# A change to a kernel

A Trainium2 kernel in raw Bass for eight cores. Each change is traced through the code before it is run; then its result is given, and at the end why.

## The inputs

From the reference program:

~~~python
kernel_name = 'mk_adj_resnorm_d2_adj_r2_c2de1d'
~~~

The reference program's inputs, by name, type and shape, before any split over the cores:

~~~text
x: float32 [128, 64, 512]
adj: float32 [64, 64]
L0_gnn_W_lang: float32 [512, 512]
L0_gnn_W_grav: float32 [512, 512]
L0_gnn_W_V: float32 [512, 512]
L0_gnn_W_O: float32 [512, 512]
L0_gnn_gate_logit: float32 []
L0_gnn_log_sigma: float32 []
L1_gnn_bias: float32 [512]
~~~

## The kernel

This version passes the check below. Parts that the changes do not touch are left out, as marked.

~~~python
from contextlib import ExitStack
import concourse.bass as bass
from concourse import mybir
CORES = 8
GRAPHS, NODES, DIM = 128, 64, 512
PART = 128
TOKENS = GRAPHS * NODES // CORES
BLOCK = 512
NB = TOKENS // BLOCK
TPB = BLOCK // PART
TILES = TOKENS // PART
DC = DIM // PART
# ... lines 13 to 18 left out
LANG, GRAV = 0, 1
Z_FILLS = 2 * DC
M_FILL = NB * Z_FILLS
Y_FILL = M_FILL + DC
# ... lines 23 to 31 left out
def build(nc, x, xT, w_langT, w_gravT, w_v, w_oT, small, bias, out):
# ... lines 33 to 36 left out
    with ExitStack() as ctx:
        def sb(name, shape, dt=fp32):
            return ctx.enter_context(nc.sbuf_tensor(name, shape, dt))
        def sem(name):
            return ctx.enter_context(nc.semaphore(name))
        stage = [sb(f"stage{n}", [PART, DC, DIM]) for n in range(4)]
        lang_raw, hT_raw0, grav_raw, hT_raw1 = stage
        v_raw, o_raw = lang_raw, hT_raw0
        x_in = [grav_raw, hT_raw1]
        o_blk = [v_raw, o_raw]
        def split_pair(name):
            return sb(f"{name}_hi", [PART, DC, DIM], fp32r), sb(f"{name}_lo", [PART, DC, DIM], fp32r)
        lang_hi, lang_lo = split_pair("lang")
        grav_hi, grav_lo = split_pair("grav")
        v_hi, v_lo = split_pair("v")
        o_hi, o_lo = split_pair("o")
        hT_split = [split_pair(f"hT{b}") for b in range(NB)]
        hT_hi, hT_lo = [p[0] for p in hT_split], [p[1] for p in hT_split]
        M_hi, M_lo = lang_hi, lang_lo
        zT = sb("zT", [PART, DC, 2, 2, BLOCK], fp32r)
        y_hi = [zT[:, t // 2, t % 2, 0, :] for t in range(TILES)]
        y_lo = [zT[:, t // 2, t % 2, 1, :] for t in range(TILES)]
        h1_hi = [(v_hi, v_lo)[t // TPB][:, t % TPB, :] for t in range(TILES)]
# ... lines 60 to 63 left out
        S = [sb(f"S{w}", [PART, TPB, NODES]) for w in range(2)]
# ... lines 65 to 79 left out
        adj2 = sb("adj2", [PART, NODES])
        mask = sb("mask", [PART, NODES])
        bias_b = sb("bias_b", [PART, DIM])
        gain = sb("gain", [PART, 2])
        wtmp = sb("wtmp", [PART, 4])
        neg_c = sb("neg_c", [PART, 1])
        scale = [sb(f"scale{w}", [PART, TPB]) for w in range(2)]
        sq_max = sb("sq_max", [PART, TPB])
        deg = [sb(f"deg{w}", [PART, TPB]) for w in range(2)]
        minus_half = sb("minus_half", [PART, TPB])
        st = [sb(f"st{n}", [PART, TILES, 6]) for n in range(2)]
        mv = [sb(f"mv{n}", [PART, TILES, 2]) for n in range(2)]
        var_e = [sb(f"var_e{n}", [PART, TILES]) for n in range(2)]
        neg_m = [sb(f"neg_m{n}", [PART, TILES]) for n in range(2)]
        rstd = [sb(f"rstd{n}", [PART, TILES]) for n in range(2)]
        shift = sb("shift", [PART, TILES])
        ring = [ctx.enter_context(nc.psum_tensor(f"ring{b}", [PART, BLOCK], fp32)) for b in range(4)]
        gram = [ctx.enter_context(nc.psum_tensor(f"gram{w}", [PART, TPB, 2, PART], fp32)) for w in range(2)]
        gram_bank = [gram[w][:, 2 * p:2 * p + 2, :, :].rearrange("p t l n -> p (t l n)")
                     for w in range(2) for p in range(2)]
# ... lines 100 to 114 stand in the diff
        v_loaded = [sem(f"v_loaded{c}") for c in range(DC)]
        o_loaded = [sem(f"o_loaded{c}") for c in range(DC)]
        small_loaded = sem("small_loaded")
        bias_loaded = sem("bias_loaded")
        x_loaded = [sem(f"x_loaded{b}") for b in range(NB)]
        out_stored = sem("out_stored")
        lang_hi_ready = sem("lang_hi_ready")
        split_hi = sem("split_hi")
        split_lo = sem("split_lo")
        split_lo_pool = sem("split_lo_pool")
        exps_ready = sem("exps_ready")
        dve_setup = sem("dve_setup")
        pool_setup = sem("pool_setup")
        filled = sem("filled")
        taken_hi = sem("taken_hi")
        taken_lo = sem("taken_lo")
        gram_filled = sem("gram_filled")
        lang_step = sem("lang_step")
        grav_step = sem("grav_step")
        k_step = sem("k_step")
# ... lines 135 to 158 left out
        LANG_HT0, GRAV_SPLIT = 2 * DC + 1, 3 * DC
        HI_GRAV, HI_HT1 = 2 * DC, 3 * DC
        HT0_HI = (1, 3, 4, 5)
        GRAV_HI = (2, 6, 7, 8)
        HT0_LO = (2, 5, 7, 9)
        GRAV_LO = (3, 10, 11, 12)
        NEG_C_DONE, SCALARS_DONE = 2, 4
        POOL_CONSTANTS, MASK_DONE, W1_DONE = 3, 6, 8
        def z_number(b, w, j):
            return b * Z_FILLS + w * DC + j
        def gram_number(b, w):
            return 2 * b + w
        def lang_at(b, name):
            return len(LANG_STEPS) * b + LANG_STEPS.index(name) + 1
        def grav_at(b, name):
            return len(GRAV_STEPS) * b + GRAV_STEPS.index(name) + 1
        def k_at(b, name):
            return len(K_STEPS) * b + K_STEPS.index(name) + 1
        def low_square(q, m):
            dst = KT[q * SQUARE:(q + 1) * SQUARE, :, m * SQUARE:(m + 1) * SQUARE]
            src = K_turned[m * SQUARE:(m + 1) * SQUARE, :, q % 2 * SQUARE:(q % 2 + 1) * SQUARE]
            return dst, src
        def scale_square(w, q, m):
            dst = scale_cols[w][q * SQUARE:(q + 1) * SQUARE, :, m % 2 * SQUARE:(m % 2 + 1) * SQUARE]
            return dst, scale_turned[w][m * SQUARE:(m + 1) * SQUARE, :, :]
        block = ctx.enter_context(nc.Block())
        @block.sync
        def _(sp):
            def load_first(c):
                sp.dma_start(lang_raw[:, c, :], w_langT[c * PART:(c + 1) * PART, :]).then_inc(lang_loaded[c], 16)
# ... lines 189 to 195 stand in the diff
            load_first(3)
            load_grav(1)
            load_grav(2)
            load_grav(3)
            sp.dma_start(small_in[:, :], small).then_inc(small_loaded, 16)
            for c in range(DC):
                sp.dma_start(hT_raw1[:, c, :], xT[1, c]).then_inc(hT1_loaded[c], 16)
            sp.wait_ge(split_lo, LANG_HT0)
            for c in range(DC):
                sp.dma_start(v_raw[:, c, :], w_v[c * PART:(c + 1) * PART, :]).then_inc(v_loaded[c], 16)
                sp.dma_start(o_raw[:, c, :], w_oT[c * PART:(c + 1) * PART, :]).then_inc(o_loaded[c], 16)
            sp.wait_ge(split_lo, GRAV_SPLIT)
            sp.dma_start(x_in[0][:, :, :], x_blk[0]).then_inc(x_loaded[0], 16)
            sp.dma_start(bias_b[:, :], bias.to_broadcast([PART, DIM])).then_inc(bias_loaded, 16)
            sp.wait_ge(split_lo_pool, DC)
            sp.dma_start(x_in[1][:, :, :], x_blk[1]).then_inc(x_loaded[1], 16)
            for t in range(TILES):
                if t in STORED_BY_ACT:
                    continue
                if t in OUT_ON_DVE:
                    sp.wait_ge(out_ready_dve, OUT_ON_DVE.index(t) + 1)
                else:
                    sp.wait_ge(out_ready, OUT_ON_ACT.index(t) + 1)
                sp.dma_start(out_tile[t], o[t]).then_inc(out_stored, 16)
            sp.wait_ge(out_stored, 16 * TILES)
        @block.tensor
        def _(pe):
            def three_pass(dst, terms, done):
                last = None
                for n, (a_hi, a_lo, b_hi, b_lo) in enumerate(terms):
                    pe.matmul(dst, a_hi, b_hi, start=n == 0, stop=False)
                    pe.matmul(dst, a_hi, b_lo, start=False, stop=False)
                    last = pe.matmul(dst, a_lo, b_hi, start=False, stop=n == len(terms) - 1)
                last.then_inc(done, 1)
# ... lines 230 to 239 stand in the diff
                    if b == 1 and w == 0 and j == 0:
                        pe.wait_ge(split_lo_pool, k + 1)
                    pe.matmul(fill_bank(n), w_hi[:, k, sl], hT_hi[b][:, k, :], start=k == 0, stop=False)
                    pe.matmul(fill_bank(n), w_hi[:, k, sl], hT_lo[b][:, k, :], start=False, stop=False)
# ... lines 244 to 251 stand in the diff
                    pe.wait_ge(grav_step, grav_at(b - 1, "WHOLE"))
                for k in range(DC):
                    pe.wait_ge(taken_lo, z_number(b, w, k) + 1)
                    for t in range(TPB):
                        sl = slice(t * PART, (t + 1) * PART)
                        last = pe.matmul(gram[w][:, t, :, :], zT[:, k, w, 0, sl], zT[:, k, w, :, sl],
                                         start=k == 0 and t % 2 == 0, stop=k == DC - 1, skip_group_check=True)
                last.then_inc(gram_filled, 1)
            def m_fill(i):
                n = M_FILL + i
                pe.wait_ge(taken_lo, n - DC + 1)
                if i == 0:
                    pe.wait_ge(split_lo_pool, 3 * DC)
                sl = slice(i * PART, (i + 1) * PART)
                three_pass(fill_bank(n), [(v_hi[:, k, sl], v_lo[:, k, sl], o_hi[:, k, :], o_lo[:, k, :])
                                          for k in range(DC)], filled)
            def y_fill(t):
                n = Y_FILL + t
                if t >= 2:
                    pe.wait_ge(taken_lo, n - 1)
                b, sl = t // TPB, slice(t % TPB * PART, (t % TPB + 1) * PART)
                for c in range(DC):
                    if t == 0:
                        pe.wait_ge(taken_lo, M_FILL + max(c + 1, 2))
                    pe.matmul(fill_bank(n), hT_hi[b][:, c, sl], M_hi[:, c, :], start=c == 0, stop=False)
                    pe.matmul(fill_bank(n), hT_hi[b][:, c, sl], M_lo[:, c, :], start=False, stop=False)
                    last = pe.matmul(fill_bank(n), hT_lo[b][:, c, sl], M_hi[:, c, :], start=False, stop=c == DC - 1)
                last.then_inc(filled, 1)
            def attend(t):
# ... lines 281 to 288 left out
                    return
                pe.wait_ge(kt_lo_ready, b + 1)
                pe.wait_ge(taken_lo, Y_FILL + t + 1)
                pe.matmul(dst, KT_hi[b][:, c, :], y_hi[t], start=False, stop=False, skip_group_check=True)
                pe.matmul(dst, KT_hi[b][:, c, :], y_lo[t], start=False, stop=False, skip_group_check=True)
                pe.matmul(dst, KT_lo[b][:, c, :], y_hi[t], start=False, stop=True, skip_group_check=True)\
                    .then_inc(attend_filled, 1)
            def mix(t):
                dst = mix_bank[t]
                pe.wait_ge(bias_seeded, t + 1)
                if t in WHOLE_TILES:
                    pe.wait_ge(w1_hi_ready, t + 1)
                    pe.wait_ge(h1_hi_ready, t + 1)
                    pe.matmul(dst, W1_whole[:, WHOLE_TILES.index(t), :], o[t], start=False, stop=True,
                              skip_group_check=True).then_inc(mix_filled, 1)
                    return
                pe.wait_ge(w1_lo_ready, t + 1)
                pe.wait_ge(h1_lo_ready, t + 1)
                pe.matmul(dst, W1_hi[:, t, :], h1_hi[t], start=False, stop=False, skip_group_check=True)
                pe.matmul(dst, W1_lo[:, t, :], h1_hi[t], start=False, stop=False, skip_group_check=True)
# ... lines 309 to 342 stand in the diff
            z_fill(1, LANG, 1)
            z_fill(1, LANG, 2)
            z_fill(1, LANG, 3)
            z_fill(1, GRAV, 0)
            gram_fill(1, LANG)
            z_fill(1, GRAV, 1)
            z_fill(1, GRAV, 2)
            z_fill(1, GRAV, 3)
            m_fill(0)
            gram_fill(1, GRAV)
            m_fill(1)
            m_fill(2)
            m_fill(3)
            y_fill(0)
            y_fill(1)
            attend(0)
            y_fill(2)
            attend(1)
            y_fill(3)
            attend(2)
# ... lines 363 to 380 left out
        def _(act):
            def split(raw, hi, c, loaded):
                act.wait_ge(loaded, 16)
                act.activation(hi[:, c, :], raw[:, c, :], ACT.Copy).then_inc(split_hi, 1)
            def take(n, dst):
                act.wait_ge(filled, n + 1)
                act.activation(dst, fill_bank(n), ACT.Copy).then_inc(taken_hi, 1)
            def take_z(b, w, j):
                if b > 0 and j == 0:
                    act.wait_ge(gram_filled, gram_number(b - 1, w) + 1)
                take(z_number(b, w, j), zT[:, j, w, 0, :])
            def take_m(i):
                take(M_FILL + i, M_hi[:, i, :])
            def take_y(t):
                if t == 0:
                    act.wait_ge(gram_filled, 2 * NB)
                take(Y_FILL + t, o[t] if t in WHOLE_TILES else y_hi[t])
            def scale_squares(b, w):
                if w == LANG:
                    act.wait_ge(lang_step, lang_at(b, "TURNED"))
                else:
                    act.wait_ge(grav_step, grav_at(b, "TURNED"))
                for q in range(QUADRANTS):
                    dst, src = scale_square(w, q, q)
                    act.activation(dst, src, ACT.Copy).then_inc(scale_own[w], 1)
# ... lines 406 to 421 left out
            def seed_x(t):
                if t % TPB == 0:
                    act.wait_ge(x_loaded[t // TPB], 16)
                if t < 2:
                    act.wait_ge(taken_lo, M_FILL + DC - 2 + t + 1)
                else:
                    act.wait_ge(h1_lo_ready, t - 1)
                act.activation(attend_bank[t % 2], x_tile[t], ACT.Copy).then_inc(x_seeded, 1)
            def seed_bias(t):
                if t == 0:
                    act.wait_ge(bias_loaded, 16)
                    act.wait_ge(lang_step, lang_at(1, "WHOLE"))
                elif t == 2:
                    act.wait_ge(grav_step, grav_at(1, "WHOLE"))
                elif t in (4, 5) and t + 2 not in WHOLE_TILES:
                    act.wait_ge(taken_lo, Y_FILL + t + 3)
                elif t in (4, 5):
                    act.wait_ge(taken_hi, Y_FILL + t + 3)
                elif t >= 6:
                    act.wait_ge(out_ready, OUT_ON_ACT.index(t - 6) + 1)
                act.activation(mix_bank[t], bias_b[:, :], ACT.Copy).then_inc(bias_seeded, 1)
            def h1_high(t):
                dst = o[t] if t in WHOLE_TILES else h1_hi[t]
                act.wait_ge(negated[0], t + 1)
                act.activation(dst, attend_bank[t % 2], ACT.Identity, bias=neg_m[0][:, t:t + 1])\
                    .then_inc(h1_hi_ready, 1)
# ... lines 448 to 452 left out
                act.activation(dst, W1[:, :], ACT.Copy, scale=rstd[0][:, t:t + 1]).then_inc(w1_hi_ready, 1)
            def out_tile_norm(t):
                act.wait_ge(shifted, t + 1)
                act.activation(o[t], mix_bank[t], ACT.Identity, bias=shift[:, t:t + 1],
                               scale=rstd[1][:, t:t + 1]).then_inc(out_ready, 1)
            def store_tile(t):
                act.wait_ge(out_ready, OUT_ON_ACT.index(t) + 1)
                act.dma_start(out_tile[t], o[t]).then_inc(out_stored, 16)
            def gate_exponentials():
                act.wait_ge(small_loaded, 16)
                act.activation(wtmp[:, 0:1], gate_in, ACT.Exp, scale=-1.0).then_inc(exps_ready, 1)
                act.activation(wtmp[:, 1:2], sigma_in, ACT.Exp, scale=-2.0).then_inc(exps_ready, 1)
            split(hT_raw0, hT_hi[0], 0, hT0_loaded[0])
            split(grav_raw, grav_hi, 0, grav_loaded[0])
            split(hT_raw0, hT_hi[0], 1, hT0_loaded[1])
            split(hT_raw0, hT_hi[0], 2, hT0_loaded[2])
            split(hT_raw0, hT_hi[0], 3, hT0_loaded[3])
            split(grav_raw, grav_hi, 1, grav_loaded[1])
            split(grav_raw, grav_hi, 2, grav_loaded[2])
            gate_exponentials()
# ... lines 473 to 508 stand in the diff
            seed_bias(1)
            take_m(1)
            take_m(2)
            seed_bias(2)
            seed_bias(3)
# ... lines 514 to 522 stand in the diff
            w1_high(0)
            take_y(2)
            seed_x(2)
            h1_high(1)
            take_y(3)
# ... lines 528 to 535 stand in the diff
            h1_high(3)
            take_y(5)
# ... lines 538 to 547 stand in the diff
            out_tile_norm(1)
            seed_x(7)
            take_y(7)
            seed_bias(5)
            seed_bias(6)
            h1_high(6)
            w1_high(6)
            seed_bias(7)
            h1_high(7)
            w1_high(7)
            out_tile_norm(2)
            out_tile_norm(3)
            out_tile_norm(4)
            out_tile_norm(5)
            out_tile_norm(6)
            store_tile(6)
        @block.vector
        def _(dve):
# ... lines 566 to 573 stand in the diff
                dve.wait_ge(split_hi, n)
                dve.tensor_tensor(lo[:, c, :], raw[:, c, :], hi[:, c, :].bitcast(fp32), ALU.subtract)\
                    .then_inc(split_lo, 1)
            def take(n, hi, lo):
                dve.wait_ge(taken_hi, n + 1)
                dve.tensor_tensor(lo, fill_bank(n), hi.bitcast(fp32), ALU.subtract).then_inc(taken_lo, 1)
            def take_z(b, w, j):
                take(z_number(b, w, j), zT[:, j, w, 0, :], zT[:, j, w, 1, :])
            def take_m(i):
                take(M_FILL + i, M_hi[:, i, :], M_lo[:, i, :])
            def take_y(t):
                take(Y_FILL + t, y_hi[t], y_lo[t])
            def gate_and_width():
                dve.wait_ge(exps_ready, 2)
                dve.tensor_scalar(wtmp[:, 2:3], wtmp[:, 0:1], 1.0, None, ALU.add).then_inc(dve_setup, 1)
                dve.tensor_scalar(neg_c[:, :], wtmp[:, 1:2], -0.5, None, ALU.mult).then_inc(dve_setup, 1)
                dve.wait_ge(dve_setup, 1)
                dve.reciprocal(gain[:, 0:1], wtmp[:, 2:3]).then_inc(dve_setup, 1)
                dve.wait_ge(dve_setup, 3)
# ... lines 593 to 599 left out
            def turn_gram(b, w):
                dve.wait_ge(gram_filled, gram_number(b, w) + 1)
                for g in range(2):
                    rows = slice(g * NODES, (g + 1) * NODES)
                    dve.transpose(turned[w][rows, :, :], gram[w][rows, :, 1, rows]).then_inc(step[w], 1)
            def sum_gram(b, w):
                dve.wait_ge(step[w], at[w](b, "TURN_B"))
                for q in range(QUADRANTS):
                    g, rows = q // 2, slice(q * SQUARE, (q + 1) * SQUARE)
                    for c in range(2):
                        mirror = slice((2 * g + c) * SQUARE, (2 * g + c + 1) * SQUARE)
                        cols, turned_cols = slice(c * SQUARE, (c + 1) * SQUARE), slice(
# ... lines 612 to 614 left out
            def whole_gram(b, w):
                dve.wait_ge(step[w], at[w](b, "SUM"))
                for g in range(2):
                    rows = slice(g * NODES, (g + 1) * NODES)
                    dve.tensor_tensor(S[w][rows, :, :], gram[w][rows, :, 1, rows], S[w][rows, :, :], ALU.add)\
                        .then_inc(step[w], 1)
            def diagonal(b, w):
                if b == 0:
                    dve.wait_ge(small_loaded, 16)
                dve.wait_ge(step[w], at[w](b, "WHOLE"))
                dve.tensor_tensor(D[w][:, :, :], S[w][:, :, :], eye_b, ALU.mult).then_inc(step[w], 1)
            def squares(b, w):
                dve.wait_ge(step[w], at[w](b, "DIAG"))
                dve.reduce_sum(scale[w][:, :], D[w][:, :, :], AX.X).then_inc(step[w], 1)
# ... lines 629 to 631 left out
            def column_factors(b, w):
                dve.wait_ge(step[w], at[w](b, "TURNED"))
                for q in range(QUADRANTS):
                    dst, src = scale_square(w, q, q ^ 1)
                    dve.tensor_copy(dst, src).then_inc(scale_off[w], 1)
# ... lines 637 to 639 left out
            def lang_squares_max(b):
                dve.wait_ge(lang_step, lang_at(b, "SQ"))
                dve.tensor_scalar(sq_max[:, :], scale[LANG][:, :], EPS * EPS, None, ALU.max).then_inc(lang_step, 1)
            def lang_positive(b):
                if b == 0:
                    dve.wait_ge(pool_setup, MASK_DONE)
                dve.wait_ge(lang_step, lang_at(b, "DIAG"))
                dve.scalar_tensor_tensor(S[LANG][:, :, :], S[LANG][:, :, :], 0.0, mask_t, ALU.max, ALU.mult)\
                    .then_inc(lang_step, 1)
            def lang_turn_norms(b):
                dve.wait_ge(rnorm_ready, b + 1)
                turn_scale(b, LANG)
# ... lines 652 to 663 left out
            def grav_rows(b):
                dve.scalar_tensor_tensor(S[GRAV][:, :, :], S[GRAV][:, :, :], -2.0, over_cols(scale[GRAV]),
                                         ALU.mult, ALU.add).then_inc(grav_step, 1)
# ... lines 667 to 689 left out
            def scale_kernel(b, w):
                dve.wait_ge(step[w], at[w](b, "FACTOR"))
                dve.tensor_tensor(S[w][:, :, :], S[w][:, :, :], over_cols(deg[w]), ALU.mult).then_inc(step[w], 1)
# ... lines 693 to 696 left out
            def turn_weights(b):
                dve.wait_ge(k_step, k_at(b, "K_SUM"))
                if b > 0:
                    dve.wait_ge(kt_diag, QUADRANTS * b)
                dve.transpose(K_turned[:, :, :], K[:, :, :]).then_inc(k_step, 1)
# ... lines 702 to 708 left out
            def kt_low(b):
                dve.wait_ge(kt_hi_ready, b + 1)
                dve.tensor_tensor(KT_lo[b][:, :, :], KT[:, :, :], KT_hi[b][:, :, :].bitcast(fp32), ALU.subtract)\
                    .then_inc(kt_lo_ready, 1)
            def residual_sums(t):
                dve.wait_ge(attend_filled, t + 1)
                dve.bn_stats(st[0][:, t, :], attend_bank[t % 2]).then_inc(sums[0], 1)
# ... lines 716 to 718 left out
            def mean_variance(n, t):
                dve.wait_ge(sums[n], t + 1)
                dve.bn_aggr(mv[n][:, t, :], st[n][:, t, :]).then_inc(moments[n], 1)
            def negate_mean(n, t):
                dve.wait_ge(moments[n], t + 1)
                dve.tensor_scalar(neg_m[n][:, t:t + 1], mv[n][:, t, 0:1], -1.0, None, ALU.mult)\
                    .then_inc(negated[n], 1)
            def guard_variance(n, t):
                dve.wait_ge(moments[n], t + 1)
                dve.tensor_scalar(var_e[n][:, t:t + 1], mv[n][:, t, 1:2], LN_EPS, None, ALU.add)\
                    .then_inc(guarded[n], 1)
            def h1_low(t):
                dve.wait_ge(h1_hi_ready, t + 1)
                dve.scalar_tensor_tensor(h1_lo[t], attend_bank[t % 2], neg_m[0][:, t:t + 1], h1_hi[t].bitcast(fp32),
                                         ALU.add, ALU.subtract).then_inc(h1_lo_ready, 1)
            def w1_low(t):
                dve.wait_ge(w1_hi_ready, t + 1)
                dve.scalar_tensor_tensor(W1_lo[:, t, :], W1[:, :], rstd[0][:, t:t + 1], W1_hi[:, t, :].bitcast(fp32),
                                         ALU.mult, ALU.subtract).then_inc(w1_lo_ready, 1)
            def out_tile_norm(t):
# ... lines 739 to 747 stand in the diff
            split(hT_raw0, hT_hi[0], hT_lo[0], 1, HT0_HI[1])
            lang_high(2)
            lang_low(2)
            split(hT_raw0, hT_hi[0], hT_lo[0], 2, HT0_HI[2])
            lang_high(3)
            lang_low(3)
            split(hT_raw0, hT_hi[0], hT_lo[0], 3, HT0_HI[3])
            split(grav_raw, grav_hi, grav_lo, 1, GRAV_HI[1])
            split(grav_raw, grav_hi, grav_lo, 2, GRAV_HI[2])
            gate_and_width()
            split(grav_raw, grav_hi, grav_lo, 3, GRAV_HI[3])
            take_z(0, LANG, 0)
            take_z(0, LANG, 1)
            take_z(0, LANG, 2)
# ... lines 762 to 795 stand in the diff
            degrees_max(0, GRAV)
            degrees_inverse(0, LANG)
            degrees_inverse(0, GRAV)
            row_factors(0, LANG)
            row_factors(0, GRAV)
            scale_kernel(0, LANG)
# ... lines 802 to 853 stand in the diff
            residual_sums(1)
# ... lines 855 to 876 stand in the diff
            mean_variance(1, 0)
            mix_sums(1)
            h1_low(3)
            take_y(5)
            w1_low(3)
            residual_sums(4)
            mean_variance(0, 4)
            negate_mean(0, 4)
            guard_variance(0, 4)
            guard_variance(1, 0)
# ... lines 887 to 892 stand in the diff
            mean_variance(0, 5)
# ... lines 894 to 900 stand in the diff
            h1_low(5)
            w1_low(5)
            mean_variance(1, 3)
            negate_mean(1, 2)
            guard_variance(1, 3)
            negate_mean(1, 3)
            residual_sums(6)
            mean_variance(0, 6)
            guard_variance(0, 6)
            negate_mean(0, 6)
            mix_sums(4)
            residual_sums(7)
            mean_variance(0, 7)
            guard_variance(0, 7)
# ... lines 915 to 922 stand in the diff
            mean_variance(1, 6)
            negate_mean(1, 5)
            guard_variance(1, 6)
            negate_mean(1, 6)
            mix_sums(7)
            mean_variance(1, 7)
            guard_variance(1, 7)
            out_tile_norm(7)
        @block.gpsimd
        def _(pool):
            def split(raw, hi, lo, c, n):
                pool.wait_ge(split_hi, n + 1)
                pool.tensor_tensor(lo[:, c, :], raw[:, c, :], hi[:, c, :].bitcast(fp32), ALU.subtract)\
                    .then_inc(split_lo_pool, 1)
            def masks_and_mix_weights():
                pool.wait_ge(pool_setup, POOL_CONSTANTS)
                pool.wait_ge(small_loaded, 16)
                pool.tensor_tensor(mask[:, :], adj_in, eye, ALU.mult).then_inc(pool_setup, 1)
                pool.tensor_tensor(adj2[:, :], adj_in, adj_in, ALU.mult).then_inc(pool_setup, 1)
                pool.wait_ge(pool_setup, POOL_CONSTANTS + 2)
                pool.tensor_tensor(mask[:, :], adj_in, mask[:, :], ALU.subtract).then_inc(pool_setup, 1)
                for g in range(2):
                    rows = slice(g * NODES, (g + 1) * NODES)
# ... lines 946 to 951 left out
            def inverse_deviation(n, t):
                sl = slice(t, t + 1)
                pool.wait_ge(guarded[n], t + 1)
                pool.tensor_tensor(rstd[n][:, sl], var_e[n][:, sl], minus_half[:, 0:1], ALU.pow)\
                    .then_inc(ln_step[n], 1)
            def out_shift(t):
                sl = slice(t, t + 1)
                pool.wait_ge(negated[1], t + 1)
                pool.wait_ge(ln_step[1], t + 1)
                pool.tensor_tensor(shift[:, sl], neg_m[1][:, sl], rstd[1][:, sl], ALU.mult).then_inc(shifted, 1)
# ... lines 962 to 965 left out
            split(hT_raw1, hT_hi[1], hT_lo[1], 0, HI_GRAV + 0)
            split(hT_raw1, hT_hi[1], hT_lo[1], 1, HI_GRAV + 1)
            split(hT_raw1, hT_hi[1], hT_lo[1], 2, HI_GRAV + 2)
            split(hT_raw1, hT_hi[1], hT_lo[1], 3, HI_GRAV + 3)
            split(v_raw, v_hi, v_lo, 0, HI_HT1 + 0)
            split(o_raw, o_hi, o_lo, 0, HI_HT1 + 1)
            split(v_raw, v_hi, v_lo, 1, HI_HT1 + 2)
            split(o_raw, o_hi, o_lo, 1, HI_HT1 + 3)
            split(v_raw, v_hi, v_lo, 2, HI_HT1 + 4)
            split(o_raw, o_hi, o_lo, 2, HI_HT1 + 5)
            split(v_raw, v_hi, v_lo, 3, HI_HT1 + 6)
            split(o_raw, o_hi, o_lo, 3, HI_HT1 + 7)
            inverse_norms(0)
            inverse_norms(1)
            inverse_deviation(0, 0)
            inverse_deviation(0, 1)
            inverse_deviation(0, 2)
            inverse_deviation(0, 3)
            inverse_deviation(0, 4)
# ... lines 985 to 992 stand in the diff
            out_shift(3)
# ... lines 994 to 1001 stand in the diff
            inverse_deviation(1, 7)
def kernel(x, adj, L0_gnn_W_lang, L0_gnn_W_grav, L0_gnn_W_V, L0_gnn_W_O, L0_gnn_gate_logit,
           L0_gnn_log_sigma, L1_gnn_bias):
    import numpy as np
    import concourse.bacc as bacc
    from concourse.bass_utils import run_bass_kernel_spmd
    x = np.ascontiguousarray(x).reshape(CORES, TOKENS, DIM)
    xT = np.ascontiguousarray(x.reshape(CORES, NB, BLOCK, DC, PART).transpose(0, 1, 3, 4, 2))
    two = PART // NODES
    scalars = [np.full((PART, 1), np.asarray(v).reshape(()), dtype=np.float32)
               for v in (L0_gnn_gate_logit, L0_gnn_log_sigma)]
    shared = {
        "w_langT": np.ascontiguousarray(np.asarray(L0_gnn_W_lang).T),
        "w_gravT": np.ascontiguousarray(np.asarray(L0_gnn_W_grav).T),
        "w_v": np.ascontiguousarray(L0_gnn_W_V),
        "w_oT": np.ascontiguousarray(np.asarray(L0_gnn_W_O).T),
        "small": np.concatenate([np.tile(np.eye(NODES, dtype=np.float32), (two, 1)), np.tile(np.asarray(adj), (two, 1)),
                                 *scalars], axis=1),
        "bias": np.ascontiguousarray(L1_gnn_bias).reshape(1, DIM),
    }
    arrays = [{"x": x[c], "xT": xT[c], **shared} for c in range(CORES)]
# ... lines 1023 to 1025 left out
    aps["out"] = nc.dram_tensor("out", (TOKENS, DIM), mybir.dt.float32, kind="ExternalOutput").ap()
    build(nc, **aps)
    res = run_bass_kernel_spmd(nc, arrays, core_ids=list(range(CORES)))
    return np.concatenate([res.results[c]["out"] for c in range(CORES)]).reshape(GRAPHS, NODES, DIM)
~~~

## The check

Each version is built for the chip and then run in the instruction-level simulator with its race detector on. The run must end, and the outputs must be finite and agree with the reference within bounds. A version can fail by a data race, a semaphore race, a deadlock, NaN or inf, wrong values, a read of memory that it has not written, or a refusal by the build. The simulator fills memory that was never written with NaN and refuses most reads of bytes that still belong to an earlier tile.

## Change 1, to the kernel above

~~~diff
--- before.py
+++ after.py
@@ -100,15 +100,16 @@
         mix_bank = gram_bank + [ring[0][:, :], ring[1][:, :]] + gram_bank[:2]
         attend_bank = [ring[2][:, :], ring[3][:, :]]
         def fill_bank(n):
-            if n in (DC, DC + 1):
-                return gram_bank[2 + n - DC]
+            if DC <= n < Z_FILLS:
+                return gram_bank[n - DC]
             if n >= Y_FILL:
                 return ring[(n - Y_FILL) % 2][:, :]
             return ring[n % 4][:, :]
         def bank_before(n):
-            earlier = [m for m in range(n) if m not in (DC, DC + 1) and m % 4 == n % 4]
+            earlier = [m for m in range(n) if not DC <= m < Z_FILLS and m % 4 == n % 4]
             return earlier[-1]
-        lang_loaded = [sem(f"lang_loaded{c}") for c in range(DC)]
+        lang_loaded_half = [sem(f"lang_loaded_half{h}") for h in range(2)]
+        lang_loaded = [None] + [sem(f"lang_loaded{c}") for c in range(1, DC)]
         hT0_loaded = [sem(f"hT0_loaded{c}") for c in range(DC)]
         grav_loaded = [sem(f"grav_loaded{c}") for c in range(DC)]
         hT1_loaded = [sem(f"hT1_loaded{c}") for c in range(DC)]
@@ -189,7 +190,11 @@
                 sp.dma_start(hT_raw0[:, c, :], xT[0, c]).then_inc(hT0_loaded[c], 16)
             def load_grav(c):
                 sp.dma_start(grav_raw[:, c, :], w_gravT[c * PART:(c + 1) * PART, :]).then_inc(grav_loaded[c], 16)
-            load_first(0)
+            half = DIM // 2
+            sp.dma_start(hT_raw0[:, 0, :], xT[0, 0]).then_inc(hT0_loaded[0], 16)
+            for h in range(2):
+                sp.dma_start(lang_raw[:, 0, h * half:(h + 1) * half], w_langT[0:PART, h * half:(h + 1) * half])\
+                    .then_inc(lang_loaded_half[h], 16)
             load_grav(0)
             load_first(1)
             load_first(2)
@@ -230,10 +235,10 @@
             def z_fill(b, w, j):
                 n = z_number(b, w, j)
                 w_hi, w_lo = ((lang_hi, lang_lo), (grav_hi, grav_lo))[w]
-                if n not in (DC, DC + 1):
+                if b > 0:
                     pe.wait_ge(taken_lo, bank_before(n) + 1)
                 sl = slice(j * PART, (j + 1) * PART)
-                begun = n in (DC, DC + 1)
+                begun = b == 0
                 for k in range(1 if begun else 0, DC):
                     if b == 0 and j == 0:
                         pe.wait_ge(split_lo, GRAV_LO[k])
@@ -244,8 +249,8 @@
                     last = pe.matmul(fill_bank(n), w_lo[:, k, sl], hT_hi[b][:, k, :], start=False, stop=k == DC - 1)
                 last.then_inc(filled, 1)
             def gram_fill(b, w):
-                if b == 0 and w == GRAV:
-                    pe.wait_ge(taken_lo, DC + 2)
+                if b == 0:
+                    pe.wait_ge(taken_lo, DC + 2 * (w + 1))
                 if b > 0 and w == LANG:
                     pe.wait_ge(lang_step, lang_at(b - 1, "WHOLE"))
                 if b > 0 and w == GRAV:
@@ -309,34 +314,45 @@
                 pe.matmul(dst, W1_hi[:, t, :], h1_lo[t], start=False, stop=True, skip_group_check=True)\
                     .then_inc(mix_filled, 1)
             def first_z():
-                for k in range(DC):
-                    pe.wait_ge(lang_hi_ready, k + 1)
+                def column(j):
+                    return slice(j * PART, (j + 1) * PART)
+                pe.wait_ge(split_hi, HT0_HI[0])
+                for h in range(2):
+                    pe.wait_ge(lang_hi_ready, h + 1)
+                    for j in (2 * h, 2 * h + 1):
+                        pe.matmul(fill_bank(j), lang_hi[:, 0, column(j)], hT_hi[0][:, 0, :], start=True, stop=False)
+                    pe.wait_ge(split_lo, 1)
+                    for j in (2 * h, 2 * h + 1):
+                        pe.matmul(fill_bank(j), lang_hi[:, 0, column(j)], hT_lo[0][:, 0, :], start=False, stop=False)
+                pe.wait_ge(split_lo, 2)
+                for j in range(DC):
+                    pe.matmul(fill_bank(j), lang_lo[:, 0, column(j)], hT_hi[0][:, 0, :], start=False, stop=False)
+                pe.wait_ge(split_lo, GRAV_LO[0])
+                for j in range(DC):
+                    bank = fill_bank(z_number(0, GRAV, j))
+                    pe.matmul(bank, grav_hi[:, 0, column(j)], hT_hi[0][:, 0, :], start=True, stop=False)
+                    pe.matmul(bank, grav_hi[:, 0, column(j)], hT_lo[0][:, 0, :], start=False, stop=False)
+                    pe.matmul(bank, grav_lo[:, 0, column(j)], hT_hi[0][:, 0, :], start=False, stop=False)
+                for k in range(1, DC):
+                    pe.wait_ge(lang_hi_ready, k + 2)
                     pe.wait_ge(split_hi, HT0_HI[k])
                     for j in range(DC):
-                        sl = slice(j * PART, (j + 1) * PART)
-                        pe.matmul(fill_bank(j), lang_hi[:, k, sl], hT_hi[0][:, k, :], start=k == 0, stop=False)
+                        pe.matmul(fill_bank(j), lang_hi[:, k, column(j)], hT_hi[0][:, k, :], start=False, stop=False)
                     pe.wait_ge(split_lo, HT0_LO[k])
                     for j in range(DC):
-                        sl = slice(j * PART, (j + 1) * PART)
-                        pe.matmul(fill_bank(j), lang_hi[:, k, sl], hT_lo[0][:, k, :], start=False, stop=False)
-                        last = pe.matmul(fill_bank(j), lang_lo[:, k, sl], hT_hi[0][:, k, :], start=False, stop=k == DC - 1)
+                        pe.matmul(fill_bank(j), lang_hi[:, k, column(j)], hT_lo[0][:, k, :], start=False, stop=False)
+                        last = pe.matmul(fill_bank(j), lang_lo[:, k, column(j)], hT_hi[0][:, k, :], start=False,
+                                         stop=k == DC - 1)
                         if k == DC - 1:
                             last.then_inc(filled, 1)
-                    if k == 0:
-                        pe.wait_ge(split_lo, GRAV_LO[0])
-                        for j in range(2):
-                            bank, sl = fill_bank(z_number(0, GRAV, j)), slice(j * PART, (j + 1) * PART)
-                            pe.matmul(bank, grav_hi[:, 0, sl], hT_hi[0][:, 0, :], start=True, stop=False)
-                            pe.matmul(bank, grav_hi[:, 0, sl], hT_lo[0][:, 0, :], start=False, stop=False)
-                            pe.matmul(bank, grav_lo[:, 0, sl], hT_hi[0][:, 0, :], start=False, stop=False)
             pe.wait_ge(pool_setup, 1)
             for n in range(WARM_UP):
                 pe.matmul(ring[0][:, 0:PART], KT[:, 0, :], KT[:, 0, :], start=True, stop=True)
             first_z()
             z_fill(0, GRAV, 0)
             z_fill(0, GRAV, 1)
+            z_fill(0, GRAV, 2)
             gram_fill(0, LANG)
-            z_fill(0, GRAV, 2)
             z_fill(0, GRAV, 3)
             z_fill(1, LANG, 0)
             gram_fill(0, GRAV)
@@ -473,36 +489,36 @@
             split(grav_raw, grav_hi, 3, grav_loaded[3])
             split(hT_raw1, hT_hi[1], 0, hT1_loaded[0])
             split(hT_raw1, hT_hi[1], 1, hT1_loaded[1])
+            split(hT_raw1, hT_hi[1], 2, hT1_loaded[2])
             take_z(0, LANG, 0)
             take_z(0, LANG, 1)
             take_z(0, LANG, 2)
             take_z(0, LANG, 3)
-            split(hT_raw1, hT_hi[1], 2, hT1_loaded[2])
             split(hT_raw1, hT_hi[1], 3, hT1_loaded[3])
+            split(v_raw, v_hi, 0, v_loaded[0])
             take_z(0, GRAV, 0)
-            split(v_raw, v_hi, 0, v_loaded[0])
             split(o_raw, o_hi, 0, o_loaded[0])
+            split(v_raw, v_hi, 1, v_loaded[1])
             take_z(0, GRAV, 1)
-            split(v_raw, v_hi, 1, v_loaded[1])
             split(o_raw, o_hi, 1, o_loaded[1])
             split(v_raw, v_hi, 2, v_loaded[2])
+            take_z(0, GRAV, 2)
             split(o_raw, o_hi, 2, o_loaded[2])
             split(v_raw, v_hi, 3, v_loaded[3])
-            take_z(0, GRAV, 2)
             split(o_raw, o_hi, 3, o_loaded[3])
             take_z(0, GRAV, 3)
             take_z(1, LANG, 0)
-            scale_squares(0, LANG)
             take_z(1, LANG, 1)
             take_z(1, LANG, 2)
+            scale_squares(0, GRAV)
             take_z(1, LANG, 3)
-            scale_squares(0, GRAV)
+            scale_squares(0, LANG)
+            take_z(1, GRAV, 0)
             exponentials(0)
-            take_z(1, GRAV, 0)
             take_z(1, GRAV, 1)
             kt_squares(0)
+            take_z(1, GRAV, 2)
             kt_high(0)
-            take_z(1, GRAV, 2)
             take_z(1, GRAV, 3)
             take_m(0)
             seed_bias(0)
@@ -514,9 +530,9 @@
             seed_x(0)
             scale_squares(1, GRAV)
             take_m(3)
+            seed_x(1)
+            take_y(0)
             scale_squares(1, LANG)
-            take_y(0)
-            seed_x(1)
             exponentials(1)
             take_y(1)
             h1_high(0)
@@ -528,8 +544,8 @@
             w1_high(1)
             seed_x(3)
             kt_squares(1)
+            h1_high(2)
             kt_high(1)
-            h1_high(2)
             take_y(4)
             w1_high(2)
             seed_x(4)
@@ -538,10 +554,10 @@
             w1_high(3)
             seed_x(5)
             h1_high(4)
+            take_y(6)
             w1_high(4)
-            take_y(6)
+            seed_bias(4)
             seed_x(6)
-            seed_bias(4)
             out_tile_norm(0)
             h1_high(5)
             w1_high(5)
@@ -566,8 +582,12 @@
             def lang_high(c):
                 dve.wait_ge(lang_loaded[c], 16)
                 dve.tensor_copy(lang_hi[:, c, :], lang_raw[:, c, :]).then_inc(lang_hi_ready, 1)
+            def lang_high_part(h):
+                part = slice(h * DIM // 2, (h + 1) * DIM // 2)
+                dve.wait_ge(lang_loaded_half[h], 16)
+                dve.tensor_copy(lang_hi[:, 0, part], lang_raw[:, 0, part]).then_inc(lang_hi_ready, 1)
             def lang_low(c):
-                dve.wait_ge(lang_hi_ready, c + 1)
+                dve.wait_ge(lang_hi_ready, c + 2)
                 dve.tensor_tensor(lang_lo[:, c, :], lang_raw[:, c, :], lang_hi[:, c, :].bitcast(fp32), ALU.subtract)\
                     .then_inc(split_lo, 1)
             def split(raw, hi, lo, c, n):
@@ -739,9 +759,10 @@
                 dve.wait_ge(ln_step[1], t + 1)
                 dve.tensor_scalar(o[t], mix_bank[t], mv[1][:, t, 0:1], rstd[1][:, t:t + 1],
                                   ALU.subtract, ALU.mult).then_inc(out_ready_dve, 1)
-            lang_high(0)
+            lang_high_part(0)
+            split(hT_raw0, hT_hi[0], hT_lo[0], 0, HT0_HI[0])
+            lang_high_part(1)
             lang_low(0)
-            split(hT_raw0, hT_hi[0], hT_lo[0], 0, HT0_HI[0])
             split(grav_raw, grav_hi, grav_lo, 0, GRAV_HI[0])
             lang_high(1)
             lang_low(1)
@@ -762,34 +783,34 @@
             take_z(0, LANG, 3)
             take_z(0, GRAV, 0)
             take_z(0, GRAV, 1)
+            take_z(0, GRAV, 2)
             turn_gram(0, LANG)
             sum_gram(0, LANG)
-            take_z(0, GRAV, 2)
+            take_z(0, GRAV, 3)
             whole_gram(0, LANG)
+            take_z(1, LANG, 0)
             diagonal(0, LANG)
-            squares(0, LANG)
-            take_z(0, GRAV, 3)
-            lang_squares_max(0)
-            lang_positive(0)
-            take_z(1, LANG, 0)
-            lang_turn_norms(0)
-            column_factors(0, LANG)
             turn_gram(0, GRAV)
             sum_gram(0, GRAV)
             take_z(1, LANG, 1)
             whole_gram(0, GRAV)
+            squares(0, LANG)
+            diagonal(0, GRAV)
             take_z(1, LANG, 2)
-            diagonal(0, GRAV)
             squares(0, GRAV)
+            lang_squares_max(0)
             grav_turn_squares(0)
             column_factors(0, GRAV)
+            grav_rows(0)
+            lang_positive(0)
             take_z(1, LANG, 3)
-            grav_rows(0)
+            lang_turn_norms(0)
             grav_distance(0)
+            column_factors(0, LANG)
             lang_rows(0)
             lang_cols(0)
+            take_z(1, GRAV, 0)
             grav_masked(0)
-            take_z(1, GRAV, 0)
             degrees(0, LANG)
             degrees(0, GRAV)
             degrees_max(0, LANG)
@@ -802,52 +823,51 @@
             scale_kernel(0, GRAV)
             sum_kernels(0)
             turn_weights(0)
+            take_z(1, GRAV, 1)
             kt_squares(0)
-            take_z(1, GRAV, 1)
             turn_gram(1, LANG)
+            take_z(1, GRAV, 2)
             kt_low(0)
-            take_z(1, GRAV, 2)
             sum_gram(1, LANG)
             take_z(1, GRAV, 3)
             whole_gram(1, LANG)
+            take_m(0)
             diagonal(1, LANG)
-            take_m(0)
-            squares(1, LANG)
             turn_gram(1, GRAV)
             sum_gram(1, GRAV)
             take_m(1)
             whole_gram(1, GRAV)
+            squares(1, LANG)
             diagonal(1, GRAV)
+            take_m(2)
+            squares(1, GRAV)
             lang_squares_max(1)
-            squares(1, GRAV)
-            take_m(2)
             grav_turn_squares(1)
             column_factors(1, GRAV)
             grav_rows(1)
             lang_positive(1)
+            take_m(3)
             lang_turn_norms(1)
             grav_distance(1)
-            take_m(3)
             column_factors(1, LANG)
+            take_y(0)
             lang_rows(1)
-            take_y(0)
             lang_cols(1)
             grav_masked(1)
             degrees(1, LANG)
             degrees(1, GRAV)
+            take_y(1)
+            residual_sums(0)
+            mean_variance(0, 0)
+            negate_mean(0, 0)
+            guard_variance(0, 0)
             degrees_max(1, LANG)
             degrees_max(1, GRAV)
             degrees_inverse(1, LANG)
             degrees_inverse(1, GRAV)
             row_factors(1, LANG)
-            take_y(1)
-            residual_sums(0)
-            mean_variance(0, 0)
-            negate_mean(0, 0)
-            guard_variance(0, 0)
             row_factors(1, GRAV)
             scale_kernel(1, LANG)
-            scale_kernel(1, GRAV)
             h1_low(0)
             take_y(2)
             w1_low(0)
@@ -855,22 +875,23 @@
             mean_variance(0, 1)
             negate_mean(0, 1)
             guard_variance(0, 1)
+            scale_kernel(1, GRAV)
             sum_kernels(1)
-            turn_weights(1)
             h1_low(1)
             take_y(3)
             w1_low(1)
             residual_sums(2)
+            turn_weights(1)
+            mean_variance(0, 2)
             kt_squares(1)
-            mean_variance(0, 2)
             negate_mean(0, 2)
             guard_variance(0, 2)
             mix_sums(0)
-            kt_low(1)
+            residual_sums(3)
             h1_low(2)
             take_y(4)
+            kt_low(1)
             w1_low(2)
-            residual_sums(3)
             mean_variance(0, 3)
             negate_mean(0, 3)
             guard_variance(0, 3)
@@ -887,6 +908,7 @@
             negate_mean(1, 0)
             mean_variance(1, 1)
             guard_variance(1, 1)
+            negate_mean(1, 1)
             mix_sums(2)
             h1_low(4)
             residual_sums(5)
@@ -894,7 +916,6 @@
             negate_mean(0, 5)
             w1_low(4)
             guard_variance(0, 5)
-            negate_mean(1, 1)
             mix_sums(3)
             mean_variance(1, 2)
             guard_variance(1, 2)
@@ -915,8 +936,8 @@
             negate_mean(0, 7)
             mix_sums(5)
             mean_variance(1, 4)
+            guard_variance(1, 4)
             mix_sums(6)
-            guard_variance(1, 4)
             mean_variance(1, 5)
             negate_mean(1, 4)
             guard_variance(1, 5)
@@ -985,8 +1006,8 @@
             inverse_deviation(1, 0)
             out_shift(0)
             inverse_deviation(1, 1)
+            out_shift(1)
             inverse_deviation(0, 5)
-            out_shift(1)
             inverse_deviation(1, 2)
             out_shift(2)
             inverse_deviation(1, 3)
@@ -994,8 +1015,8 @@
             inverse_deviation(0, 6)
             inverse_deviation(0, 7)
             inverse_deviation(1, 4)
+            out_shift(4)
             inverse_deviation(1, 5)
-            out_shift(4)
             inverse_deviation(1, 6)
             out_shift(5)
             out_shift(6)
~~~

### Trace

1. Hunks in order.
- `fill_bank`/`bank_before`: fills 4..7 (block 0 GRAV) go to `gram_bank[0..3]`; new semaphores `lang_loaded_half[0..1]`; `lang_loaded[0]` becomes None.
- sync: chunk 0 of `hT_raw0`, then `lang_raw` chunk 0 in two halves of 256 columns.
- `z_fill`: ring wait only for b > 0; block 0 starts at k=1.
- `gram_fill`: block 0 waits `taken_lo` 6 or 8.
- `first_z`: rewritten by halves; opens all four GRAV groups. PE order: GRAV 2 goes before `gram_fill(0, LANG)`.
- ACT: splits, takes, `scale_squares`, `seed_x`, `kt_high`, `seed_bias(4)` moved.
- DVE: `lang_high_part`, `lang_low` wait c+2, chunk-0 split moved ahead, block steps reordered.
- Pool: `out_shift(1)` and `out_shift(4)` earlier.

2. Constants: DC=4, NB=2, Z_FILLS=8, M_FILL=16, Y_FILL=20. A `gram[w]` is 4·2·128·4 = 4096 bytes, two banks; with four ring banks, PSUM is the full 8. `gram_bank[0,1]` is `gram[0]`, `[2,3]` is `gram[1]`.

3. Can `gram_fill(0, LANG)` overwrite a z result not yet taken? GRAV j=0,1 are fills 4,5 in `gram[0]`. The wait is `DC + 2 * (w + 1)` = 6, so takes 0..5 have finished on DVE, and each DVE take follows the ACT one through `taken_hi`. For GRAV the wait is 8, covering fills 6,7 in `gram[1]`. Closed by that line.

4. Ring reuse: `bank_before(8)` is 0 (4 and 7 are skipped), wait 1; n=11 gives 3, wait 4; n=12 gives 8, wait 9; n=15 gives 11, wait 12. `m_fill(0)` waits 13, which is fill 12's take. Block 0 needs no ring wait: LANG fills 0..3 are first users after the warm-up, on the same PE. The Trainium skill's TensorE page says matmuls start and complete in program order, so the warm-up write to `ring[0]` lands first.

5. Accumulation flags. `first_z` issues `start=True` once per bank j=0..3 (h=0: 0,1; h=1: 2,3), later matmuls `start=False`; k=3's last carries stop. The GRAV groups open with `start=True` in four different banks, and `z_fill` continues at k=1 with `start=k == 0` false. The Trainium skill's PSUM page makes a first matmul clear bits over one bank and the written quadrants only, so the eight open groups, one per bank, do not clear each other.

6. Counts on the new start. DVE `split_lo`: hT0 chunk 0 →1, `lang_low(0)` →2, grav 0 →3, lang 1 →4, hT0 1 →5, lang 2 →6, hT0 2 →7, lang 3 →8, hT0 3 →9, grav 1..3 →10..12. These fit HT0_LO[1:] = 5,7,9, GRAV_LO = 3,10,11,12 and LANG_HT0 = 9. HT0_LO[0] = 2 differs from the chunk's new count 1, but `first_z` uses literal 1 for `hT_lo` and 2 for `lang_lo`. `lang_hi_ready`: halves 1,2; chunks 1..3 give 3,4,5; PE waits k+2, DVE c+2.

7. Does PE read an unwritten half? At h=0 columns 0..255 are read after `lang_hi_ready` 1, at h=1 columns 256..511 after 2. `hT_hi[0]` chunk 0 is behind `HT0_HI[0]` = 1. `lang_low(0)` reads both halves of `lang_raw`; DVE has waited on both half semaphores at 16. `grav_hi` chunk 0 is covered by `split_lo` 3, since DVE waited `split_hi` 2. Each half DMA has its own semaphore, and the visible uses of `lang_loaded` are `load_first(1..3)` and `lang_high(1..3)`, so None is not touched.

8. ACT numbering: `split_hi` 1..8 unchanged, hT1 9..12, then v0,o0,v1,o1,v2,o2,v3,o3 = 13..20. Pool's n+1 for HI_HT1+0..7 is 13..20, same order. Fits.

9. Do the step semaphores still match? Lists LANG_STEPS and GRAV_STEPS are left out, but the DVE order per chain is unchanged: LANG turn, sum, whole, diagonal, squares, max, positive, norms; GRAV turn, sum, whole, diagonal, squares, turned, rows, distance. `grav_rows` has no wait of its own, yet still follows `column_factors(b, GRAV)`, which waits for "TURNED", issued after squares. `lang_positive(0)` still carries the mask wait before `grav_masked`. All takes stay in ascending n on both engines.

10. Deadlock in block 0? ACT `scale_squares(0, GRAV)` stands after `take_z(1, LANG, 2)` and waits for `grav_turn_squares(0)`, which DVE issues after its take of that fill. DVE's `take_z(1, LANG, 3)` comes after it, and ACT reaches that take next. `scale_squares(0, LANG)` needs `lang_turn_norms(0)`, issued on DVE before `grav_distance`. `take_z(1, GRAV, 0)` on ACT precedes `exponentials(0)`; DVE takes it before `grav_masked`. No cycle in the printed waits; the bodies of `exponentials` and `grav_masked` are left out.

11. Block 1: `seed_x(1)` waits `taken_lo` 16+4-2+1+1 = 20, which is M3's low take. ACT's `take_m(3)` precedes it, and DVE reaches `take_m(3)` after `lang_positive(1)`, needing only earlier ACT work. `y_fill(0)` needs 20, then `take_y(0)`; `scale_squares(1, LANG)` needs `lang_turn_norms(1)`, which comes before DVE's `take_y(0)`. Ordered.

12. The moved `residual_sums(3)` is the sharpest: now before `h1_low(2)` and `take_y(4)`. It waits `attend_filled` 4. `attend(3)` needs `x_seeded` 4: `seed_x(3)` waits `h1_lo_ready` 2, and stands on ACT ahead of `kt_squares(1)` and `h1_high(2)`. It also needs `taken_lo` 24, `take_y(3)`, earlier on DVE. The rest of PE's order (lines 363 to 380) is left out; the printed pattern puts `y_fill(t + 1)` before `attend(t)`, and `y_fill(4)` needs only 23. A `mix(2)` or `y_fill(6)` ahead of `attend(3)` would block, but nothing printed suggests one.

13. `turn_weights(1)` now follows `residual_sums(2)`, which needs `attend(2)`, seeded by `seed_x(2)` after `h1_low(0)`. ACT's `kt_squares(1)` waits on it, and `h1_high(2)` waits `negated[0]` 3, issued after DVE's `kt_squares(1)`. `kt_low(1)` after `take_y(4)`: ACT runs `kt_high(1)` then `take_y(4)`. No loop. KT reuse: DVE's `kt_low(0)` waited `kt_hi_ready` 1, so ACT's old read is finished.

14. Tail: `take_y(6)` needs `y_fill(6)`, waiting `taken_lo` 25. DVE's printed takes end at 5, consistent with 6 and 7 being whole tiles; `seed_bias(4)` then waits `taken_hi` 27, which the preceding `take_y(6)` gives, so `ring[0]` is free. Pool `out_shift(1)` needs `negated[1]` 2, now issued before `mix_sums(2)`. `out_shift(4)` needs 5: `negate_mean(1, 4)` follows `mix_sums(6)`, whose `mix(6)` needs `inverse_deviation(0, 6)`, earlier on Pool. Sequence counts stay ascending.

15. Weighing: no printed line gives a race, wrong flag, missing write or cycle. Riskiest access is GRAV fills 6,7 sharing `gram[1]` with `gram_fill(0, GRAV)`, closed by the wait at 8; the remaining doubt is PE's unprinted order around `attend(3)`. The forecast is a pass.

Verdict before the run: it passes the check (chance of passing: 86 in 100).

### Result

The version passed the check. It also gave the right result on a Trainium2 chip.

## Why change 1 passed

A near version failed with a data race:

~~~text
PsumBankConflict: PSUM bank conflict (core 0): PE WRITE(gram1) and the earlier Activation READ(gram1) both use PSUM bank 6, partitions 0-31, and nothing orders them: the earlier instruction is Activation instruction #26 and engine PE is only synchronized with Activation instructions through #23.
Prior Instruction I-717 : ACT Activation wait:S[filled]>=7 out=[dt.float32r@zT_set+5120:[[8192, 128], [1, 512]]] in=[dt.float32@gram1_set:[[1024, 128], [1, 512]], 0, 1, 0] func=ActivationFunctionType.Copy  update:S[taken_hi]++1
[cut]
~~~

From that version to this one:

~~~diff
--- before.py
+++ after.py
@@ -250,6 +250,6 @@
                 last.then_inc(filled, 1)
             def gram_fill(b, w):
-                if b == 0 and w == LANG:
-                    pe.wait_ge(taken_lo, DC + 2)
+                if b == 0:
+                    pe.wait_ge(taken_lo, DC + 2 * (w + 1))
                 if b > 0 and w == LANG:
                     pe.wait_ge(lang_step, lang_at(b - 1, "WHOLE"))
~~~

The easiest place to break is the new home of fills 6 and 7. `gram_bank[n - DC]` puts them in `gram[1]`, and `gram_fill(0, GRAV)` later writes both banks of that tensor. Its per-chunk wait, `z_number(b, w, k) + 1`, is only 5 at k=0, and `z_fill(1, LANG, 0)` before it waits for 1. Neither covers fill 6 or 7. `pe.wait_ge(taken_lo, DC + 2 * (w + 1))` asks for 8 when w is GRAV. DVE's take waits on `taken_hi`, so count 8 means that both engines have finished reading fills 0 to 7.

The near version waited for 6, and only for LANG. Its message names the ACT read with `filled` >= 7 and output offset 5120, which is 2·2048 + 1024: fill 6, GRAV column 2, in `gram1`. PE was ordered only through ACT #23. In the new ACT order the take of fill 5, two splits and the take of fill 6 follow one another, so #26 is three instructions later, as the wait for 6 predicts.

The message gives the checker's rule. The Trainium skill's PSUM page also says that two engines on one bank and quadrant at once raise an error and mostly corrupt the read. The near version on a chip: not run.

The trace in hindsight. The forecast was right. Step 3 decided it: the wait of 6 frees `gram[0]` and the wait of 8 frees `gram[1]`; step 15 named the same access as the riskiest. Steps 9, 10 and 13 rested partly on left-out bodies and step lists, step 12 on PE's unprinted order around `attend(3)`, and step 14 on the unprinted `WHOLE_TILES`. The pass settles for this program that no hang lay there; it also ran right on the chip.

To carry over. When a fill is moved into a PSUM bank that a later matmul group overwrites, recompute the highest fill number held in that tensor and check that the group's first write waits for its last reader. The group's waits on its own operands may be lower.
